# A change to a kernel

A Trainium2 kernel in raw Bass for eight cores. Each change is traced through the code before it is run; then its result is given, and at the end why.

## The inputs

From the reference program:

~~~python
kernel_name = 'mk_cond_seq_d4_seqx_r4_31fcd0'
~~~

The reference program's inputs, by name, type and shape, before any split over the cores:

~~~text
x: float32 [16, 256, 256]
cond_2048: float32 [16, 512]
mask_BxSx1_fk1: float32 [16, 256, 1]
mask_BxS_ff1: float32 [16, 256]
mask_BxS_ik0: int32 [16, 256]
L0_cond_ln_w: float32 [256]
L0_cond_ln_b: float32 [256]
L0_cond_Wq: float32 [256, 256]
L0_cond_bq: float32 [256]
L0_cond_Wk: float32 [256, 256]
L0_cond_bk: float32 [256]
L0_cond_Wv: float32 [256, 256]
L0_cond_bv: float32 [256]
L0_cond_W_emb: float32 [512, 512]
L0_cond_b_emb: float32 [512]
L0_cond_ln2_w: float32 [256]
L0_cond_ln2_b: float32 [256]
L0_cond_W_out: float32 [256, 256]
L0_cond_b_out: float32 [256]
L1_cond_norm_w: float32 [256]
L1_cond_norm_b: float32 [256]
L1_cond_q_w: float32 [256, 256]
L1_cond_q_b: float32 [256]
L1_cond_k_w: float32 [256, 256]
L1_cond_k_b: float32 [256]
L1_cond_v_w: float32 [256, 256]
L1_cond_v_b: float32 [256]
L1_cond_emb_w: float32 [512, 512]
L1_cond_emb_b: float32 [512]
L1_cond_sb_norm_w: float32 [256]
L1_cond_sb_norm_b: float32 [256]
L1_cond_out_w: float32 [256, 256]
L1_cond_out_b: float32 [256]
L2_cond_norm_scale: float32 [256]
L2_cond_norm_bias: float32 [256]
L2_cond_Wq: float32 [256, 256]
L2_cond_bq: float32 [256]
L2_cond_Wk: float32 [256, 256]
L2_cond_bk: float32 [256]
L2_cond_Wv: float32 [256, 256]
L2_cond_bv: float32 [256]
L2_cond_film_emb_W: float32 [512, 512]
L2_cond_film_emb_b: float32 [512]
L2_cond_film_norm_scale: float32 [256]
L2_cond_film_norm_bias: float32 [256]
L2_cond_film_out_W: float32 [256, 256]
L2_cond_film_out_b: float32 [256]
L3_cond_ln_g: float32 [256]
L3_cond_ln_b: float32 [256]
L3_cond_ada_w: float32 [768, 512]
L3_cond_ada_b: float32 [768]
L3_cond_in_proj_w: float32 [1024, 256]
L3_cond_conv_w: float32 [512, 4]
L3_cond_conv_b: float32 [512]
L3_cond_x_proj_w: float32 [96, 512]
L3_cond_dt_proj_w: float32 [512, 64]
L3_cond_dt_proj_b: float32 [512]
L3_cond_A_log: float32 [512, 16]
L3_cond_D_param: float32 [512]
L3_cond_out_proj_w: float32 [256, 512]
~~~

## The kernel

This version passes the check below. Parts that the changes do not touch are left out, as marked.

~~~python
from contextlib import ExitStack
import numpy as np
import concourse.bass as bass
from concourse import mybir
F32 = mybir.dt.float32
BF16 = mybir.dt.bfloat16
I32 = mybir.dt.int32
ALU = mybir.AluOpType
ACT = mybir.ActivationFunctionType
AX = mybir.AxisListType
P = 128
CORES = 8
B, T, D = 2, 256, 256
E = 512
TT = T // P
FT = D // P
KE = E // P
BT = B * T
EPS = 1e-5
LANES = range(B)
LINEAR_STEP = {0: 0, 2: 1}
HEADS = (8, 16, 16)
DI, N, RANK, TAPS = 2 * D, 16, 64, 4
MT = DI // P
# ... lines 25 to 27 left out
BLOCKS = BT // P
SH = HEADS[1]
DH = D // SH
# ... lines 31 to 45 left out
VECTORS = tuple((f"{n}{l}", FT) for l in range(3) for n in ("ln_w", "ln_b")) \
# ... lines 47 to 49 left out
    + (("conv", MT * TAPS), ("conv_b", MT), ("dt_b", MT), ("d", MT), ("a_log", MT * N),
       ("keep0", B * TT), ("keep1", B * TT))
VECTOR_COLUMNS = sum(w for _, w in VECTORS)
ROWS = {0: ("bq", "bv", "b_out"), 1: ("bv", "b_out"), 2: ("bq", "bv", "b_out")}
class Signal:
    def __init__(self, sem, per=1):
        self.sem, self.per = sem, per
    def nth(self, step, n):
        return step * self.per + n
class Turn(Signal):
    def __init__(self, sem, lane):
        super().__init__(sem, B)
# ... lines 62 to 64 left out
def wait(eng, signal, step, n=1):
    eng.wait_ge(signal.sem, signal.nth(step, n))
# ... lines 67 to 74 left out
def shaped(view, shape):
    names = "abcdef"[:len(shape)]
    sizes = dict(zip(names, shape))
    return view.rearrange(f"p ({' '.join(names)}) -> p {' '.join(names)}", **sizes)
class Cutter:
    def __init__(self, keep):
        self.keep, self.at = keep, {}
    def cut(self, store, shape, partitions=P):
# ... lines 83 to 86 left out
def stay_warm(pe, spare, ident, n):
    for _ in range(n):
        pe.matmul(spare[:, 0:P], ident[:], ident[:], start=True, stop=True)
class Persistent:
    def __init__(self, nc, ctx):
        def sb(name, shape, dt=F32):
            return ctx.enter_context(nc.sbuf_tensor(name, shape, dt))
        self.x = sb("x_rows", [P, B * TT, D])
        self.ident = sb("ident", [P, P])
        self.vectors = sb("vectors", [P, VECTOR_COLUMNS])
        self.col = columns_of(self.vectors)
        self.mod_scale = [sb(f"mod_scale{l}", [P, FT, B]) for l in range(4)]
        self.mod_shift = [sb(f"mod_shift{l}", [P, FT, B]) for l in range(4)]
        self.in_w = sb("in_w", [P, FT, 2 * DI])
        self.x_w = sb("x_w", [P, MT, XR])
        self.dt_w = sb("dt_w", [RANK, DI])
        self.gate = sb("gate", [P, B, D])
        self.out_w = sb("out_w", [P, MT, D])
        self.gated_out_w = sb("gated_out_w", [P, B, MT, D])
# ... lines 106 to 108 left out
        self.eps = sb("eps", [P, TT])
# ... lines 110 to 113 left out
        self.psum = ctx.enter_context(nc.psum_tensor("psum", [P, 8 * BT], F32))
        self.mamba_w_in = ctx.enter_context(nc.semaphore("mamba_w_in"))
        self.stored = ctx.enter_context(nc.semaphore("stored"))
def attention_layers(nc, ctx, a, keep):
# ... lines 118 to 122 left out
    def lanes_cut(store, *shape):
        return [cutter.cut(store, shape) for _ in LANES]
    def lanes(name, shape, dt=F32):
        return [sb(f"{name}_{p}", shape, dt) for p in LANES]
    def sem(name):
        return ctx.enter_context(nc.semaphore(name))
    def signals(name, per=1):
        return [Signal(sem(f"{name}_{p}"), per) for p in LANES]
    def turns(name):
        both = sem(f"{name}_by_lane")
        return [Turn(both, p) for p in LANES]
    x, ident, col = keep.x, keep.ident, keep.col
# ... lines 135 to 138 left out
    row = [{n: row_store[l][:, i, :] for i, n in enumerate(ROWS[l])} for l in range(3)]
    key_mask = [sb("key_mask0", [P, B, T]), None, sb("key_mask2", [P, B, T], I32)]
    keep2_raw = sb("keep2_raw", [P, B * TT], I32)
    keep2 = sb("keep2", [P, B * TT])
    keep_row = [col["keep0"], col["keep1"], keep2[:]]
    block_mask = [sb("block_mask0", [P, P]), None, sb("block_mask2", [P, P])]
    cond = sb("cond", [P, KE, B])
    cond_wide = sb("cond_wide", [P, KE, HEAD_ROWS])
    pick = sb("pick", [P, B])
    pick_wide = sb("pick_wide", [P, B, P])
    emb_rows = [sb(f"emb_rows{l}", [P, (3 if l == 3 else 2) * D]) for l in range(4)]
    emb = [sb(f"emb{l}", [P, 2 * FT, B]) for l in range(4)]
    gain = [sb(f"gain{l}", [P, FT, B]) for l in range(4)]
# ... lines 152 to 157 left out
    feats = lanes_cut("feats", FT, T)
    mask_bias = lanes("mask_bias", [P, T])
    k_feats = lanes_cut("linear", FT, T)
# ... lines 161 to 166 left out
    q_feats = lanes_cut("heads", FT, T)
# ... lines 168 to 171 left out
    mask_pad = lanes("mask_pad", [P, T])
    k_pad = lanes_cut("scores", GROUPS_OF_HEADS, T)
    q_pad = lanes_cut("scores", GROUPS_OF_HEADS, T)
# ... lines 175 to 179 left out
    probs = [t[:, at:at + HG * T].rearrange("p (h s t) -> p h s t", h=HG // 2, s=TT)
             for t, at in ((flat[0], HG * T), (flat[1], HG * T), (flat[2], 0), (flat[2], HG * T))]
    y_heads = [flat[p][:, 0:HG * T].rearrange("p (g t) -> p g t", t=T) for p in LANES]
# ... lines 183 to 185 left out
    def upper(bank):
        return bank[:, 512:1024]
    emb_bank = [upper(bank) for bank in (bank_b[1], bank_a[0], bank_b[1], bank_a[0])]
    emb_ps = [upper(bank)[:, 0:2 * FT * B].rearrange("p (m b) -> p m b", b=B)
              for bank in (bank_b[1], bank_b[1], bank_a[0], bank_b[1])]
    gate_bank = upper(bank_a[1])
    gate_ps = upper(bank_b[0]).rearrange("p (b d) -> p b d", b=B)
    key_slot, query_slot = [bank_a[0], bank_b[0]], [bank_b[0], bank_b[0]]
    def block_in(slot, m):
        return (upper(slot) if m else slot)[:, 0:T]
# ... lines 196 to 200 left out
    def by_feat(bank):
        return bank[:, 0:FT * T].rearrange("p (f t) -> p f t", f=FT)
    def by_row(bank):
        return bank[:, 0:TT * D].rearrange("p (t f) -> p t f", t=TT)
    def by_group(bank):
        return bank[:].rearrange("p (g t) -> p g t", g=GROUPS_OF_HEADS)
    def by_pair(bank):
        return bank[:].rearrange("p (h s t) -> p h s t", h=HG // 2, s=TT)
# ... lines 209 to 227 left out
        sem(n) for n in ("cond_ready", "emb_rowed", "emb_copied", "emb_done", "mod_step"))
    pad_made, key_prepared = turns("pad_made"), signals("key_prepared")
    gate_done, gate_ready, rate_step = (sem(n) for n in ("gate_done", "gate_ready", "rate_step"))
    N_FILLS = 3 * B
# ... lines 232 to 255 left out
    def turn_rows(pe, target, source, done):
# ... lines 257 to 259 left out
        last.then_inc(done.sem, 1)
    def project_rows(pe, target, source, weight, done):
# ... lines 262 to 265 left out
        last.then_inc(done.sem, 1)
    def project_feats(pe, bank, source, weight, done):
        for m in range(FT):
            for k in range(FT):
                last = pe.matmul(by_feat(bank)[:, m, :], weight[:, k, m * P:(m + 1) * P], source[:, k, :],
                                 start=(k == 0), stop=(k == FT - 1))
        last.then_inc(done.sem, 1)
# ... lines 273 to 359 left out
    def project_blocks(pe, p, target, n, done, blocks):
        for m in blocks:
# ... lines 362 to 364 left out
            last.then_inc(done[p].sem, 1)
    def head_rows(tile, j, g):
        return tile[j * HEAD_ROWS:(j + 1) * HEAD_ROWS, g, :]
    def scores(pe, slots, left, right, g, done):
# ... lines 369 to 373 left out
        last.then_inc(done.sem, 1)
# ... lines 375 to 473 left out
    def scalar_begin(act, l):
        for p in LANES:
            wait(act, x_turned[p], l)
            for f in range(FT):
                last = act.activation(feats[p][:, f, :], by_feat(bank_a[p])[:, f, :], ACT.Identity,
                                      bias=col[f"ln_b{l}"][:, f:f + 1], scale=col[f"ln_w{l}"][:, f:f + 1])
            last.then_inc(feats_ready[p].sem, 1)
    def scalar_end(act, l):
        act.wait_ge(mod_step, MOD_STEPS * (l + 1))
        for p in LANES:
            wait(act, h_turned[p], l)
            for f in range(FT):
                last = act.activation(feats[p][:, f, :], h_turn[l][p][:, f, :], ACT.Silu,
                                      bias=keep.mod_shift[l][:, f, p:p + 1], scale=keep.mod_scale[l][:, f, p:p + 1])
            last.then_inc(h_ready[p].sem, 1)
    def scalar_linear(act, l):
        i = LINEAR_STEP[l]
        act.activation(warm[:], keep.eps[:], ACT.Exp)
        for p in LANES:
            wait(act, k_masked[p], i)
            for f in range(FT):
                last = act.activation(k_feats[p][:, f, :], k_feats[p][:, f, :], ACT.Exp, bias=k_negmax[p][:, f:f + 1],
# ... lines 496 to 498 left out
        act.activation(q_rows[0][:], q_rows[0][:], ACT.Exp).then_inc(q_exp[0].sem, 1)
        if l == 2:
            scale_values(act, 0, l, v_rows[0], by_row(upper(bank_a[0])))
        for p in LANES:
            wait(act, k_turned[p], i)
            act.activation(k_rows[p][:], by_row(bank_b[p]), ACT.Copy).then_inc(k_ready[p].sem, 1)
        wait(act, q_shifted[1], i)
        act.activation(q_rows[1][:], q_rows[1][:], ACT.Exp).then_inc(q_exp[1].sem, 1)
        for p in LANES:
            wait(act, q_turned[p], i)
            act.activation(q_feats[p][:], by_feat(upper(bank_b[p])), ACT.Copy).then_inc(q_ready[p].sem, 1)
        if l == 0:
            act.activation(keep.decay_rate[:], col["a_log"], ACT.Exp).then_inc(rate_step, 1)
        act.activation(warm[:], keep.eps[:], ACT.Silu)
        if l == 0:
            copy_rows(act, 0)
    def scale_values(act, p, l, rows_out, source):
        wait(act, v_done[p], l)
        for t in range(TT):
            last = act.activation(rows_out[:, t], source[:, t], ACT.Copy, scale=keep_row[l][:, p * TT + t:p * TT + t + 1])
        last.then_inc(v_scaled[p].sem, 1)
    def copy_rows(act, l):
        act.wait_ge(emb_rowed, l + 1)
        last = act.activation(emb_rows[l][:, 0:2 * D], emb_bank[l], ACT.Copy)
        if l == 3:
            last = act.activation(emb_rows[l][:, 2 * D:3 * D], gate_bank[:, 0:D], ACT.Copy)
        last.then_inc(emb_copied, 1)
    def prepare_keys(act, p):
        wait(act, pad_made[p], 0)
        for g in range(GROUPS_OF_HEADS):
            act.activation(k_pad[p][:, g, :], mask_pad[p][:], ACT.Identity, bias=col["bk1"][:, g:g + 1],
                           scale=col["other_rows"][:, g % 2:g % 2 + 1]).then_inc(key_prepared[p].sem, 1)
    def scalar_softmax(act):
        for p in LANES:
            for g in range(GROUPS_OF_HEADS):
                wait(act, query_done[p], 0, g // 2 + 1)
                act.activation(q_pad[p][:, g, :], block_in(query_slot[p], g // 2), ACT.Identity, bias=col["bq1"][:, g:g + 1],
                               scale=col["data_rows"][:, g % 2:g % 2 + 1]).then_inc(query_ready[p].sem, 1)
            if p == 0:
                prepare_keys(act, 1)
        act.activation(warm[:], keep.eps[:], ACT.Exp)
        for p in LANES:
            scale_values(act, p, 1, v_heads[p][:, :, :, 0:DH], heads_of(by_row(value_slot[p])))
        for p in LANES:
            for u in range(PAIRS_OF_HEADS):
# ... lines 544 to 549 left out
                act.activation(probs[n % len(probs)], by_pair(score_ring[n % len(score_ring)]), ACT.Exp)\
                   .then_inc(exp_ready[p].sem, 1)
        wait(act, pv_done[1], 0, GROUPS_OF_HEADS)
        act.activation(y_heads[1][:, 2:4, :], by_group(head_slot)[:, 2:4, :], ACT.Copy).then_inc(yh_ready[1].sem, 1)
        act.activation(warm[:], keep.eps[:], ACT.Silu)
    def modulate(dve, l):
# ... lines 556 to 558 left out
        dve.tensor_tensor(emb[l][:], emb_ps[l], col[f"emb_b{l}"].unsqueeze(2).broadcast_to([P, 2 * FT, B]), ALU.add)\
           .then_inc(mod_step, 1)
        dve.wait_ge(mod_step, n + 1)
        dve.tensor_scalar(gain[l][:], emb[l][:, scale, :], 1.0, None, ALU.add).then_inc(mod_step, 1)
        dve.wait_ge(mod_step, n + 2)
        dve.tensor_tensor(keep.mod_scale[l][:], gain[l][:], col[f"mod_w{l}"].unsqueeze(2).broadcast_to([P, FT, B]),
                          ALU.mult).then_inc(mod_step, 1)
        dve.tensor_tensor(gain[l][:], gain[l][:], col[f"mod_b{l}"].unsqueeze(2).broadcast_to([P, FT, B]), ALU.mult)\
           .then_inc(mod_step, 1)
        dve.wait_ge(mod_step, n + 4)
        dve.tensor_tensor(keep.mod_shift[l][:], gain[l][:], emb[l][:, shift, :], ALU.add).then_inc(mod_step, 1)
    def row_stats(dve, p, source, done):
# ... lines 571 to 575 left out
        last.then_inc(done.sem, 1)
    def row_norm(dve, p, l, source, rstd_done, done):
        wait(dve, rstd_done, l)
        for t in range(TT):
            last = dve.tensor_scalar(rows[p][:, t, :], source[:, t, :], mean_var[p][:, t, 0:1], rstd[p][:, t:t + 1],
                                     ALU.subtract, ALU.mult)
        last.then_inc(done.sem, 1)
    def gpsimd_bias(pool, l):
        for p in LANES:
# ... lines 585 to 590 left out
            pool.tensor_tensor(v_bias[p][:], row[l]["bv"].unsqueeze(1).broadcast_to([P, TT, D]),
                               keep_row[l][:, p * TT:(p + 1) * TT].unsqueeze(2).broadcast_to([P, TT, D]), ALU.mult)\
                .then_inc(bias_kept[p].sem, 1)
    def gpsimd_values(pool, p, l, scaled, bias):
        wait(pool, v_scaled[p], l - 1)
        wait(pool, bias_kept[p], l)
        pool.tensor_tensor(scaled, scaled, bias, ALU.add).then_inc(v_ready[p].sem, 1)
# ... lines 598 to 603 left out
    def row_rstd(pool, p, l, stats_done, done, nth):
        wait(pool, stats_done, l)
        pool.tensor_tensor(rstd[p][:], mean_var[p][:, :, 1], keep.eps[:], ALU.add).then_inc(eps_added[p], 1)
        pool.wait_ge(eps_added[p], nth)
        pool.tensor_tensor(rstd[p][:], rstd[p][:], keep.minus_half[:], ALU.pow).then_inc(done.sem, 1)
# ... lines 609 to 611 left out
    def add_bias(dve, l):
        for p in LANES:
            dve.tensor_tensor(x_lane(p), x_lane(p), row[l]["b_out"].unsqueeze(1).broadcast_to([P, TT, D]), ALU.add)\
               .then_inc(bias_added[p].sem, 1)
    def add_x(dve, l, p):
        wait(dve, out_done[p], l)
        wait(dve, bias_added[p], l)
        dve.tensor_tensor(x_lane(p), h_out[l][p], x_lane(p), ALU.add).then_inc(x_ready[p].sem, 1)
# ... lines 620 to 626 left out
    def vector_end(dve, l):
# ... lines 628 to 644 left out
        if l == 0:
            dve.wait_ge(rate_step, 1)
            dve.tensor_scalar(keep.decay_rate[:], keep.decay_rate[:], -1.0, None, ALU.mult).then_inc(rate_step, 1)
        if l == 2:
# ... lines 649 to 651 left out
            dve.tensor_tensor(keep.gate[:], gate_ps, gate_b[:].unsqueeze(1).broadcast_to([P, B, D]), ALU.add)\
# ... lines 653 to 660 left out
    def vector_linear(dve, l):
# ... lines 662 to 669 left out
        for p in LANES:
            if l == 0:
                dve.tensor_scalar(mask_bias[p][:], key_mask[l][:, p, :], 1.0, 1e6, ALU.subtract, ALU.mult)\
                   .then_inc(mask_made[p].sem, 1)
            else:
                dve.tensor_scalar(mask_bias[p][:], key_mask[l][:, p, :], 1.0, -1e30, ALU.is_equal, ALU.mult)\
                   .then_inc(mask_made[p].sem, 1)
        for p in LANES:
            wait(dve, k_done[p], i)
            wait(dve, mask_made[p], i)
            for f in range(FT):
                last = dve.scalar_tensor_tensor(k_feats[p][:, f, :], by_feat(bank_b[p])[:, f, :],
                                                col[f"bk{l}"][:, f:f + 1], mask_bias[p][:], ALU.add, ALU.add)
# ... lines 683 to 685 left out
        for p in LANES:
            wait(dve, q_done[p], i)
            dve.tensor_tensor(q_rows[p][:], by_row(bank_a[p]), row[l]["bq"].unsqueeze(1).broadcast_to([P, TT, D]),
                              ALU.add).then_inc(q_read[p].sem, 1)
# ... lines 690 to 693 left out
            dve.tensor_tensor(by_head(q_rows[p][:], heads), by_head(q_rows[p][:], heads),
                              q_max[p][:, 0:n_q].unsqueeze(2).broadcast_to([P, n_q, dh]), ALU.subtract)\
               .then_inc(q_shifted[p].sem, 1)
            if p == 0:
                for lane in LANES:
                    wait(dve, k_exp[lane], i)
                    dve.reciprocal(k_sum[lane][:], k_sum[lane][:]).then_inc(k_inverted[lane].sem, 1)
                    if v_first:
                        wait(dve, k_inverted[lane], i)
                        for f in range(FT):
                            last = dve.tensor_scalar(k_feats[lane][:, f, :], k_feats[lane][:, f, :],
                                                     k_sum[lane][:, f:f + 1], None, ALU.mult)
                        last.then_inc(k_normed[lane].sem, 1)
        for p in (LANES if l == 0 else (1,)):
# ... lines 708 to 711 left out
            for t in range(TT):
                last = dve.scalar_tensor_tensor(v_rows[p][:, t, :], by_row(upper(bank_a[p]))[:, t, :],
                                                keep_row[l][:, p * TT + t:p * TT + t + 1], v_bias[p][:, t, :],
                                                ALU.mult, ALU.add)
            last.then_inc(v_ready[p].sem, 1)
        for p in LANES:
# ... lines 718 to 720 left out
            if v_first:
                last = dve.tensor_tensor(att[p][:], got, block_mask[l][:].unsqueeze(1).broadcast_to([P, FT, P]),
                                         ALU.mult)
            else:
                for f in range(FT):
                    last = dve.scalar_tensor_tensor(att[p][:, f, :], got[:, f, :], k_sum[p][:, f:f + 1],
                                                    block_mask[l][:], ALU.mult, ALU.mult)
            last.then_inc(att_ready[p].sem, 1)
        for p in LANES:
            wait(dve, q_exp[p], i)
            dve.tensor_reduce(q_rsum[p][:, 0:n_q], by_head(q_rows[p][:], heads), AX.X, ALU.add)\
# ... lines 732 to 734 left out
        for p in LANES:
            wait(dve, y_done[p], i)
            wait(dve, q_inverted[p], i)
            dve.tensor_tensor(by_head(y[p][:], heads), by_head(by_row(bank_b[p]), heads),
                              q_rsum[p][:, 0:n_q].unsqueeze(2).broadcast_to([P, n_q, dh]), ALU.mult)\
               .then_inc(y_ready[p].sem, 1)
    def pad_key_mask(dve):
        dve.wait_ge(mask_in[1], 16 * B)
        for p in LANES:
            dve.tensor_scalar(mask_pad[p][:], mask_pad[p][:], 1.0, 1e6, ALU.subtract, ALU.mult).then_inc(pad_made[p].sem, 1)
    def vector_softmax(dve):
        l = 1
        def keys(p):
            for g in range(GROUPS_OF_HEADS):
                wait(dve, key_done[p], 0, g // 2 + 1)
                wait(dve, key_prepared[p], 0, g + 1)
                dve.scalar_tensor_tensor(k_pad[p][:, g, :], block_in(key_slot[p], g // 2), col["data_rows"][:, g % 2:g % 2 + 1],
                                         k_pad[p][:, g, :], ALU.mult, ALU.add).then_inc(key_ready[p].sem, 1)
# ... lines 753 to 758 left out
        def shift_query(p):
            wait(dve, max_turned[p], 0)
            dve.tensor_tensor(q_pad[p][:], by_group(max_slot[p]), q_pad[p][:], ALU.add).then_inc(query_shifted[p].sem, 1)
# ... lines 762 to 778 left out
    def divide_heads(dve, p, half):
# ... lines 780 to 786 left out
        ins = dve.tensor_tensor(y[p][:, :, half * P:(half + 1) * P].rearrange("p t (h e) -> p t h e", e=DH),
                                got[:, :, 0:DH].rearrange("p (t h) e -> p t h e", t=TT),
                                rsum.rearrange("p (t h) -> p t h", t=TT).unsqueeze(3).broadcast_to([P, TT, SH // 2, DH]), ALU.mult)
        if half == 1:
            ins.then_inc(y_ready[p].sem, 1)
    def sync_program(sp):
# ... lines 793 to 810 left out
        sp.dma_start(keep.in_w[:], k_tiles(a["in_w"])).then_inc(keep.mamba_w_in, 16)
# ... lines 812 to 817 left out
    def gpsimd_program(pool):
        n = [0]
        def make(ins):
            n[0] += 1
            ins.then_inc(made, 1)
# ... lines 823 to 826 left out
        make(pool.memset(keep.eps[:], EPS))
        make(pool.memset(keep.minus_half[:], -0.5))
        for j in range(KE):
            pool.memset(cond_wide[:, j, B:HEAD_ROWS], 0.0).then_inc(filled, 1)
        make(pool.memset(pick[:], 0.0))
        for j in range(KE):
            make(pool.affine_select(out=pick[:], in_=pick[:], compare_op=ALU.not_equal, fill=1.0,
                                    base=-j * HEAD_ROWS, pattern=[[-1, B]], channel_multiplier=1))
        make(pool.tensor_copy(pick_wide[:], pick[:].unsqueeze(2).broadcast_to([P, B, P])))
        gpsimd_rstd(pool, 0, "x")
        for l in (0, 2):
            dh = D // HEADS[l]
            make(pool.memset(block_mask[l][:], 1.0))
            view = block_mask[l][:].rearrange("p (h e) -> p h e", e=dh)
            make(pool.affine_select(out=view, in_=view, compare_op=ALU.is_ge, fill=0.0, base=0,
                                    pattern=[[-dh, P // dh], [0, dh]], channel_multiplier=1))
            make(pool.affine_select(out=view, in_=view, compare_op=ALU.is_ge, fill=0.0, base=dh - 1,
# ... lines 844 to 847 left out
        wait(pool, bias_kept[B - 1], 0)
# ... lines 849 to 892 left out
    def scalar_program(act):
# ... lines 894 to 897 left out
        act.activation(cond_wide[:, :, 0:B], cond[:], ACT.Silu).then_inc(cond_ready, 1)
# ... lines 899 to 930 left out
TILE_GROUPS = (ENDS,
               ((TWO, 4, 2), (FOUR, 0, 4), (TWO, 10, 2), (FOUR, 6, 4), (TWO, 12, 2), (LOW, 14, 2)),
               ((HIGH, 12, 2), (TWO, 14, 2), (FOUR, 0, 4), (TWO, 4, 2), (FOUR, 6, 4), (TWO, 10, 2)),
               ENDS)
GROUPS = [(m,) + group for m in range(MT) for group in TILE_GROUPS[m]]
SPREADS = ((0, 4), (4, 2), (6, 4), (10, 2), (12, 4), (12, 2), (14, 2))
SHARES = {FOUR: (FOUR, LOW, HIGH), TWO: (TWO,), LOW: (FOUR, LOW), HIGH: (FOUR, HIGH)}
def first_state(g):
    return sum(count for _, _, _, count in GROUPS[0:g])
def scanned_first(g):
# ... lines 941 to 946 stand in the diff
def mamba(nc, ctx, a, keep, x_turned, out):
    l = 3
    ND, NH, NS = 6, 3, 3
    WHOLE_PAIRS = MT * PAIRS - TAIL // 2
    WHOLE = MT * N - TAIL
    cutter = Cutter(keep)
    def cut(store, *shape):
        return cutter.cut(store, shape)
    def sb(name, shape, dt=F32):
        return ctx.enter_context(nc.sbuf_tensor(name, shape, dt))
    def sem(name):
        return ctx.enter_context(nc.semaphore(name))
    col, ident, x = keep.col, keep.ident, keep.x
    feats = cut("w1_vo", FT, BT)
    u_act, z_act = cut("w1_padded", MT, BT), cut("emb_w0", MT, BT)
# ... lines 962 to 965 left out
    dt = [cut("emb_w2", BT) for _ in range(2)]
    dtu_t = [cut("emb_w2", BLOCKS, P) for _ in range(2)]
    b_t = sb("b_t", [P, BLOCKS, N])
    m_warm = sb("m_warm", [P, TT])
    spread = [cut("w0" if i < 4 else "y", BLOCKS, P) if i < 5 else sb(f"spread{i}", [P, BLOCKS, P]) for i in range(len(SPREADS))]
    decay = [cut("w2", BT) if i < 4 else sb(f"decay{i}", [P, BT]) for i in range(ND)]
    state = [cut("linear", 2, BT) for _ in range(NH)]
    seen = [cut("emb_w3", 2, BT) for _ in range(NS)]
    y_rows = cut("y", BLOCKS, P)
    y_gated = cut("heads", MT, BT)
    out_rows = cut("feats", B * TT, D)
    fours, twos = keep.psum[:, 0:4 * BT], keep.psum[:, 4 * BT:6 * BT]
    y_bank, front = shaped(keep.psum[:, 6 * BT:7 * BT], (BLOCKS, P)), keep.psum[:, 7 * BT:8 * BT]
# ... lines 979 to 996 stand in the diff
    dtu_turned, dtu_t_ready = sem("dtu_turned"), sem("dtu_t_ready")
    reset, decay_ready, inflow_done, state_ready, seen_ready = (
        sem(n) for n in ("reset", "decay_ready", "inflow_done", "state_ready", "seen_ready"))
    part_ready, part_seen, last_seen = sem("part_ready"), sem("part_seen"), sem("last_seen")
    skip_ready = sem("skip_ready")
# ... lines 1002 to 1007 stand in the diff
        return view.rearrange("p (b t) -> p b t", b=B)
    def block_columns(view, k):
        return view.rearrange("p (t k) -> p t k", k=BLOCKS)[:, :, k]
    def place_of(g):
        place = GROUPS[g][1]
        return {FOUR: fours, TWO: twos, LOW: fours[:, 0:2 * BT], HIGH: fours[:, 2 * BT:4 * BT]}[place]
    def inflow_view(s):
        g, n = STATES[s]
# ... lines 1016 to 1022 stand in the diff
            mask, shape = keep.row_mask4, [P, BLOCKS, QUARTER, 4]
        else:
            view = spread[i][:].rearrange("p k (t j) -> p k t j", j=2)
# ... lines 1026 to 1032 stand in the diff
        eng.tensor_tensor(dtu[:], dt[m % 2][:], u_act[:, m, :], ALU.mult).then_inc(dtu_ready, 1)
    PART_PAIRS = range(WHOLE_PAIRS, MT * PAIRS)
    def lane_columns(b):
        return slice(b * T, (b + 1) * T)
    def c_pair(q):
        n = STATES[2 * q][1]
        return c_rep[:, n:n + 2, :]
    def see_part(eng, b, q):
        at = lane_columns(b)
        return eng.tensor_tensor(seen[q % NS][:, :, at], state[q % NH][:, :, at], c_pair(q)[:, :, at], ALU.mult)
    def sync_program(sp):
# ... lines 1044 to 1049 left out
        for b in LANES:
            sp.wait_ge(out_ready, b + 1)
            sp.dma_start(out[b].rearrange("(t p) d -> p t d", p=P), out_rows[:, b * TT:(b + 1) * TT, :])\
              .then_inc(keep.stored, 16)
        sp.wait_ge(keep.stored, 16 * B)
    def gpsimd_program(pool):
        for j in range(ND):
            pool.memset(by_element(decay[j][:])[:, :, 0:1], 0.0).then_inc(reset, 1)
        pool.wait_ge(keep.mamba_w_in, 16 * 4)
        pool.wait_ge(conv_begun, 1)
        for b in LANES:
# ... lines 1061 to 1070 stand in the diff
                if q == WHOLE_PAIRS:
                    break
                if m == 0:
                    pool.wait_ge(c_in[j], 16)
                pool.wait_ge(state_ready, 2 * q + 2)
                if q >= NS:
                    pool.wait_ge(y_added, q - NS + 1)
                pool.tensor_tensor(seen[q % NS][:], state[q % NH][:], c_pair(q), ALU.mult)\
                    .then_inc(seen_ready, 1)
        for q in PART_PAIRS:
            pool.wait_ge(part_ready, 2 * (q - WHOLE_PAIRS) + 2)
            pool.wait_ge(y_added, q - NS + 1)
            see_part(pool, 0, q).then_inc(part_seen, 1)
    def tensor_program(pe):
        def project_in(out_tile, e, done):
            for k in range(FT):
                last = pe.matmul(out_tile, keep.in_w[:, k, e * P:(e + 1) * P], feats[:, k, :],
                                 start=(k == 0), stop=(k == FT - 1))
# ... lines 1089 to 1098 stand in the diff
              .then_inc(dbl_done, 1)
        def project_dt(m):
            if m >= 3:
                pe.wait_ge(y_ready, m - 2)
            pe.matmul(dt_bank(m), keep.dt_w[:, m * P:(m + 1) * P], dt_rows[:], start=True, stop=True)\
              .then_inc(dt_done, 1)
        def turn_b():
            for k in range(BLOCKS):
                last = pe.transpose(b_bank[:, k, :], block_columns(bc_rows[RANK:RANK + N, :], k),
                                    ident[RANK:RANK + N, RANK:RANK + N])
            last.then_inc(b_turned, 1)
        def turn_dtu(m):
            pe.wait_ge(dtu_ready, m + 1)
            for k in range(BLOCKS):
                last = pe.transpose(front[:, k * P:(k + 1) * P], block_columns(dtu[:], k), ident[:])
            last.then_inc(dtu_turned, 1)
# ... lines 1115 to 1121 stand in the diff
            rows_each = QUARTER if count == 4 else 2 * QUARTER
            for k in range(BLOCKS):
                for r in range(P // rows_each):
                    at = slice(r * rows_each, (r + 1) * rows_each)
                    tile = place_of(g)[:, r * BT:(r + 1) * BT]
                    target = tile.rearrange("p (t k j) -> p t k j", k=BLOCKS, j=count)[:, :, k, :]
                    last = pe.matmul(target, dtu_t[m % 2][at, k, :], spread[i][at, k, :], start=True, stop=True)
            last.then_inc(inflow_done, 1)
        def add_y(q):
            m, j = divmod(q, PAIRS)
# ... lines 1132 to 1137 stand in the diff
                    pe.matmul(y_bank[:, k, :], u_act[:, m, k * P:(k + 1) * P], ident[:], is_transpose=True,
                              start=(k == 0), stop=(k == BLOCKS - 1), skip_group_check=True)
            for i in range(2):
                for k in range(BLOCKS):
                    last = pe.matmul(y_bank[:, k, :], seen[q % NS][:, i, k * P:(k + 1) * P], ident[:], is_transpose=True,
                                     start=False, stop=(k == BLOCKS - 1), skip_group_check=True)
            last.then_inc(y_added, 1)
        def add_part(b, q):
            for i in range(2):
                for k in range(b * TT, (b + 1) * TT):
                    last = pe.matmul(y_bank[:, k, :], seen[q % NS][:, i, k * P:(k + 1) * P], ident[:], is_transpose=True,
                                     start=False, stop=True, skip_group_check=True)
            return last
        def turn_y(m):
# ... lines 1152 to 1155 left out
            for k in range(BLOCKS):
                last = pe.matmul(front[:, k * P:(k + 1) * P], y_rows[:, k, :], ident[:], is_transpose=True,
# ... lines 1158 to 1165 left out
        def project_out(b, m):
            for t in range(TT):
                last = pe.matmul(out_bank[b][:, t, :], y_gated[:, m, b * T + t * P:b * T + (t + 1) * P],
                                 keep.gated_out_w[:, b, m, :], start=(m == 0 and t == 0),
                                 stop=(m == MT - 1 and t == TT - 1), skip_group_check=True)
            if m == MT - 1:
                last.then_inc(out_done, 1)
        pe.wait_ge(keep.mamba_w_in, 16 * 4)
        for b in LANES:
            pe.wait_ge(feats_ready, b + 1)
# ... lines 1176 to 1194 stand in the diff
                if m + 1 == MT and n == 4:
                    turn_y(m - 1)
                for g in group_at(s):
                    if g + 1 < len(GROUPS):
                        make_inflow(g + 1)
# ... lines 1200 to 1208 stand in the diff
                else:
                    if n == 8:
                        pe.wait_ge(gated, B)
                        pe.wait_ge(y_ready, 3)
                    if n in (8, 9, 10):
                        project_out(0, n - 8)
                    if n == 12:
                        pe.wait_ge(state_ready, N * m + 12)
                    if n in (12, 13, 14):
                        project_out(1, n - 12)
        for i, q in enumerate(PART_PAIRS):
# ... lines 1220 to 1235 left out
    def scalar_program(act):
        def soften(m, part):
            bias = col["dt_b"][:, m:m + 1]
            if part == 0:
                act.wait_ge(dt_done, m + 1)
                act.activation(soft[:], dt_bank(m), ACT.Abs, bias=bias).then_inc(soft_step, 1)
                if m > 0:
                    act.activation(dt_bank(m), dt_bank(m), ACT.Relu, bias=bias).then_inc(relu_ready, 1)
            if part == 1:
                act.wait_ge(soft_step, 3 * m + 1)
                act.activation(soft[:], soft[:], ACT.Exp, scale=-1.0).then_inc(soft_step, 1)
            if part == 2:
                act.wait_ge(soft_step, 3 * m + 2)
                act.activation(soft[:], soft[:], ACT.Ln, bias=1.0).then_inc(soft_step, 1)
        def copy_dtu(m):
            act.wait_ge(dtu_turned, m + 1)
            act.activation(dtu_t[m % 2][:].rearrange("p k d -> p (k d)"), front[:], ACT.Copy).then_inc(dtu_t_ready, 1)
        def copy_y(m):
            act.wait_ge(y_added, PAIRS * (m + 1))
            act.activation(y_rows[:], y_bank[:], ACT.Copy).then_inc(y_copied, 1)
        def copy_y_last(b):
            blocks = slice(b * TT, (b + 1) * TT)
            act.wait_ge(y_added, WHOLE_PAIRS + 1 + b)
            act.activation(y_rows[:, blocks, :], y_bank[:, blocks, :], ACT.Copy).then_inc(y_copied, 1)
        def make_skip(m):
            act.activation(u_act[:, m, :], u_act[:, m, :], ACT.Copy, scale=col["d"][:, m:m + 1]).then_inc(skip_ready, 1)
        for b in LANES:
            wait(act, x_turned[b], l)
            for f in range(FT):
# ... lines 1265 to 1295 stand in the diff
                act.wait_ge(reset, ND)
            for n in range(N):
                s = m * N + n
                if s >= ND:
                    act.wait_ge(state_ready, s - ND + 1)
# ... lines 1301 to 1335 stand in the diff
               .then_inc(relu_ready, 1)
        def make_dt(m):
            dve.wait_ge(soft_step, 3 * m + 3)
            dve.wait_ge(relu_ready, m + 1)
            dve.tensor_tensor(dt[m % 2][:], dt_bank(m), soft[:], ALU.add).then_inc(dt_ready, 1)
        def scan(m, n):
            s = m * N + n
            for g in group_at(s):
                dve.wait_ge(inflow_done, g + 1)
            dve.wait_ge(decay_ready, s + 1)
            if n % 2 == 0 and s // 2 >= NH:
                dve.wait_ge(seen_ready, s // 2 - NH + 1)
            dve.tensor_tensor_scan(state[s // 2 % NH][:, n % 2, :], decay[s % ND][:], inflow_view(s), 0.0,
                                   ALU.mult, ALU.add).then_inc(state_ready, 1)
        def scan_part(b, n):
            s, at = (MT - 1) * N + n, lane_columns(b)
            if b == 0:
                for g in group_at(s):
                    dve.wait_ge(inflow_done, g + 1)
                dve.wait_ge(decay_ready, s + 1)
                if n % 2 == 0:
                    dve.wait_ge(seen_ready, s // 2 - NH + 1)
            dve.tensor_tensor_scan(state[s // 2 % NH][:, n % 2, at], decay[s % ND][:, at], inflow_view(s)[:, at], 0.0,
# ... lines 1359 to 1378 stand in the diff
                if 0 < m < MT - 1 and n == 14:
                    finish_y(m - 1)
        for b in LANES:
            for n in range(N - TAIL, N):
                scan_part(b, n)
        dve.wait_ge(part_ready, 2 * TAIL)
        dve.wait_ge(c_in[PAIRS - 1], 16)
# ... lines 1386 to 1391 stand in the diff
                              z_act[:, MT - 1, lane_columns(b)], ALU.mult).then_inc(lane_ready, 1)
        for b in LANES:
            dve.wait_ge(out_done, b + 1)
            dve.tensor_tensor(out_rows[:, b * TT:(b + 1) * TT, :], x[:, b * TT:(b + 1) * TT, :], out_bank[b], ALU.add)\
               .then_inc(out_ready, 1)
    return sync_program, gpsimd_program, tensor_program, scalar_program, vector_program
def network(nc, a, out):
    with ExitStack() as ctx:
        keep = Persistent(nc, ctx)
        x_turned, first = attention_layers(nc, ctx, a, keep)
        last = mamba(nc, ctx, a, keep, x_turned, out)
        with nc.Block() as block:
            @block.sync
            def _(sp):
# ... lines 1406 to 1408 left out
            def _(pool):
# ... lines 1410 to 1412 left out
            def _(pe):
# ... lines 1414 to 1416 left out
            def _(act):
# ... lines 1418 to 1420 left out
            def _(dve):
# ... lines 1422 to 1424 left out
def kernel(**inputs):
# ... lines 1426 to 1428 left out
    arrays = [{} for _ in range(CORES)]
# ... lines 1430 to 1434 left out
    def split(name, layout=lambda v: v):
        return [layout(given[name][c * B:(c + 1) * B]) for c in range(CORES)]
    def columns(v):
        return v.reshape(-1, P).T
    layer = [
        dict(zip(("ln_w", "ln_b", "q", "bq", "k", "bk", "v", "bv", "out", "b_out", "emb_w", "emb_b", "mod_w", "mod_b"),
                 (given[f"L{l}_cond_{n}"] for n in names)))
        for l, names in enumerate((
# ... lines 1443 to 1458 left out
    def padded_mask(m):
        rows = np.ones((len(m), HG, HEAD_ROWS, T), m.dtype)
        for g in range(2):
            rows[:, :, mask_row(g)] = m[:, None]
        return rows.reshape(len(m), P, T)
# ... lines 1464 to 1467 left out
    ssm = {n: given[f"L3_cond_{n}"] for n in ("ln_g", "ln_b", "ada_w", "ada_b", "in_proj_w", "conv_w", "conv_b", "x_proj_w",
                                              "dt_proj_w", "dt_proj_b", "A_log", "D_param", "out_proj_w")}
    vector = {f"{n}{l}": columns(layer[l][n]) for l in range(3) for n in ("ln_w", "ln_b", "emb_b", "mod_w", "mod_b")}
    vector.update(bk0=columns(layer[0]["bk"]), bk2=columns(layer[2]["bk"]), bq1=columns(pad_bias["bq"]),
                  bk1=columns(pad_bias["bk"]), data_rows=columns(which.reshape(-1)), other_rows=columns(1 - which.reshape(-1)))
    vector.update(emb_b3=columns(ssm["ada_b"][0:2 * D]), mod_w3=columns(ssm["ln_g"]), mod_b3=columns(ssm["ln_b"]),
                  conv=ssm["conv_w"].reshape(MT, P, TAPS).transpose(1, 0, 2).reshape(P, MT * TAPS),
                  conv_b=columns(ssm["conv_b"]), dt_b=columns(ssm["dt_proj_b"]), d=columns(ssm["D_param"]),
                  a_log=ssm["A_log"].reshape(MT, P, N).transpose(1, 0, 2).reshape(P, MT * N))
    keep_rows = {"keep0": split("mask_BxSx1_fk1", columns), "keep1": split("mask_BxS_ff1", columns)}
    vectors = [np.concatenate([keep_rows[n][c] if n in keep_rows else vector[n] for n, _ in VECTORS], axis=1)
               for c in range(CORES)]
    a = {
# ... lines 1481 to 1488 left out
        "emb_w": [tensor(f"emb_w{l}", [layer[l]["emb_w"] if l < 3 else ssm["ada_w"].T]) for l in range(4)],
# ... lines 1490 to 1493 left out
        "in_w": tensor("in_proj", [ssm["in_proj_w"].T]), "x_w": tensor("x_proj", [ssm["x_proj_w"].T]),
        "dt_w": tensor("dt_proj", [ssm["dt_proj_w"].T]), "out_w": tensor("out_proj", [ssm["out_proj_w"].T]),
        "c_dram": nc.dram_tensor("c_rows", (N, BT), F32).ap(),
    }
    out = nc.dram_tensor("out", (B, T, D), F32, kind="ExternalOutput").ap()
# ... lines 1499 to 1501 left out
~~~

## The check

Each version is built for the chip and then run in the instruction-level simulator with its race detector on. The run must end, and the outputs must be finite and agree with the reference within bounds. A version can fail by a data race, a semaphore race, a deadlock, NaN or inf, wrong values, a read of memory that it has not written, or a refusal by the build. The simulator fills memory that was never written with NaN and refuses most reads of bytes that still belong to an earlier tile.

## Change 1, to the kernel above

~~~diff
--- before.py
+++ after.py
@@ -941,6 +941,7 @@
     earlier = [i for i in range(g) if GROUPS[i][1] in SHARES[GROUPS[g][1]]]
     return first_state(earlier[-1] + 1) if earlier else 0
 STATES = [(g, GROUPS[g][2] + j) for g in range(len(GROUPS)) for j in range(GROUPS[g][3])]
+DVE_SPREADS, POOL_SPREADS = (1, 2), (0, 3, 4, 5, 6)
 PAIRS = N // 2
 LAG = 2
 TAIL = 4
@@ -979,18 +980,17 @@
     def bank(i):
         return fours[:, i * BT:(i + 1) * BT] if i < 4 else twos[:, (i - 4) * BT:(i - 3) * BT]
     feat_bank = fours[:, 0:2 * BT].rearrange("p (b f t) -> p b f t", b=B, f=FT)
-    x_bank = [bank(2), bank(3), bank(4), bank(5)]
-    z_bank = [bank(0), bank(1), bank(2), bank(3)]
     dbl_bank = y_bank[:].rearrange("p k d -> p (k d)")
+    z_bank = [bank(0), dbl_bank, front, front]
     b_bank = bank(5)[:, 0:BLOCKS * N].rearrange("p (k n) -> p k n", n=N)
     lane_bank = [bank(4)[:, 0:T], dbl_bank[:, 0:T]]
     out_bank = [half.rearrange("p (t d) -> p t d", d=D) for half in (front, bank(5))]
     gated, feats_ready = sem("gated"), sem("m_feats_ready")
-    x_done, z_done, conv_begun, conv_step, conv_ready = (
-        sem(n) for n in ("x_done", "z_done", "conv_begun", "conv_step", "conv_ready"))
+    x_done, z_done, conv_begun, conv_step, z_kept = (
+        sem(n) for n in ("x_done", "z_done", "conv_begun", "conv_step", "z_kept"))
     u_ready, z_ready = sem("u_ready"), sem("z_ready")
     dbl_done, bc_copied = sem("dbl_done"), sem("bc_copied")
-    b_turned, b_ready, spread_ready = sem("b_turned"), sem("b_ready"), sem("spread_ready")
+    b_turned, b_ready, pool_spread, dve_spread = sem("b_turned"), sem("b_ready"), sem("pool_spread"), sem("dve_spread")
     c_out, c_in = sem("c_out"), [sem(f"c_in{j}") for j in range(N // 2)]
     dt_done, soft_step, relu_ready, dt_ready, dtu_ready = (
         sem(n) for n in ("dt_done", "soft_step", "relu_ready", "dt_ready", "dtu_ready"))
@@ -1002,6 +1002,16 @@
     y_added, y_copied, y_summed, y_ready = sem("y_added"), sem("y_copied"), sem("y_summed"), sem("y_ready")
     lane_summed, lane_ready = sem("lane_summed"), sem("lane_ready")
     out_done, out_ready = sem("m_out_done"), sem("m_out_ready")
+    X_PIECES = [(m, b) for b in LANES for m in (0, 1)] + [(2, None), (3, None)]
+    CONV_ORDER = [(piece, late) for b in LANES for late in range(1, TAPS) for piece in X_PIECES[2 * b:2 * b + 2]] \
+        + [(X_PIECES[4 + i], late) for i, late in ((0, 1), (0, 2), (1, 1), (0, 3), (1, 2), (1, 3))]
+    CONV_DONE = {m: max(i for i, (piece, _) in enumerate(CONV_ORDER) if piece[0] == m) + 1 for m in range(MT)}
+    def x_piece(m, b):
+        return bank(2 + m) if b is None else bank(2 + b)[:, m * T:(m + 1) * T]
+    def u_piece(m, b):
+        return u_act[:, m, :] if b is None else u_act[:, m, b * T:(b + 1) * T]
+    def taps_of(view, b):
+        return by_element(view) if b is None else view.unsqueeze(1)
     def dt_bank(m):
         return bank(4) if m == 0 else front[:]
     def by_element(view):
@@ -1016,7 +1026,7 @@
         return place_of(g).rearrange("p (t j) -> p t j", j=GROUPS[g][3])[:, :, s - first_state(g)]
     def group_at(s):
         return [g for g in range(len(GROUPS)) if first_state(g) == s]
-    def spread_b(eng, i):
+    def spread_b(eng, i, done):
         first, count = SPREADS[i]
         if count == 4:
             view = spread[i][:].rearrange("p k (t j) -> p k t j", j=4)
@@ -1026,7 +1036,7 @@
             mask, shape = keep.row_mask2, [P, BLOCKS, 2 * QUARTER, 2]
         eng.tensor_tensor(view, b_t[:, :, first:first + count].unsqueeze(2).broadcast_to(shape),
                           mask[:].unsqueeze(1).unsqueeze(3).broadcast_to(shape), ALU.mult)\
-           .then_inc(spread_ready, 1)
+           .then_inc(done, 1)
     def make_dtu(eng, m):
         eng.wait_ge(dt_ready, m + 1)
         eng.wait_ge(u_ready, m + 1)
@@ -1061,10 +1071,10 @@
             pool.tensor_tensor(keep.gated_out_w[:, b], keep.out_w[:],
                                keep.gate[:, b, :].unsqueeze(1).broadcast_to([P, MT, D]), ALU.mult).then_inc(gated, 1)
         pool.wait_ge(b_ready, 1)
-        for i in range(len(SPREADS)):
-            if i == 1:
+        for i in POOL_SPREADS:
+            if i == POOL_SPREADS[1]:
                 pool.wait_ge(dtu_ready, 1)
-            spread_b(pool, i)
+            spread_b(pool, i, pool_spread)
         for m in range(MT):
             for j in range(PAIRS):
                 q = m * PAIRS + j
@@ -1089,10 +1099,9 @@
             last.then_inc(done, 1)
         def project_lane(b, m):
             for k in range(FT):
-                last = pe.matmul(x_bank[m][:, b * T:(b + 1) * T], keep.in_w[:, k, m * P:(m + 1) * P],
+                last = pe.matmul(x_piece(m, b), keep.in_w[:, k, m * P:(m + 1) * P],
                                  feats[:, k, b * T:(b + 1) * T], start=(k == 0), stop=(k == FT - 1))
-            if b == B - 1:
-                last.then_inc(x_done, 1)
+            last.then_inc(x_done, 1)
         def project_dbl(m):
             pe.wait_ge(u_ready, m + 1)
             pe.matmul(dbl_bank[0:XR, :], keep.x_w[:, m, :], u_act[:, m, :], start=(m == 0), stop=(m == MT - 1))\
@@ -1115,7 +1124,10 @@
         def make_inflow(g):
             m, _, first, count = GROUPS[g]
             i = SPREADS.index((first, count))
-            pe.wait_ge(spread_ready, i + 1)
+            if i in DVE_SPREADS:
+                pe.wait_ge(dve_spread, DVE_SPREADS.index(i) + 1)
+            else:
+                pe.wait_ge(pool_spread, POOL_SPREADS.index(i) + 1)
             pe.wait_ge(dtu_t_ready, m + 1)
             if scanned_first(g) > 0:
                 pe.wait_ge(state_ready, scanned_first(g))
@@ -1132,6 +1144,8 @@
             pe.wait_ge(seen_ready, q + 1)
             if j == 0 and m > 0:
                 pe.wait_ge(y_copied, m)
+            if q == 0:
+                pe.wait_ge(z_kept, 1)
             if j == 0:
                 pe.wait_ge(skip_ready, m + 1)
                 for k in range(BLOCKS):
@@ -1176,19 +1190,19 @@
             for m in (0, 1):
                 project_lane(b, m)
         for m in (2, 3):
-            project_in(x_bank[m], m, x_done)
-        for m in (0, 1):
-            project_in(z_bank[m], MT + m, z_done)
-        for m in range(MT):
+            project_in(x_piece(m, None), m, x_done)
+        project_dbl(0)
+        project_in(z_bank[0], MT, z_done)
+        for m in (1, 2, 3):
             project_dbl(m)
         pe.wait_ge(bc_copied, 1)
         project_dt(0)
         turn_b()
-        for m in (2, 3):
-            project_in(z_bank[m], MT + m, z_done)
+        project_in(z_bank[1], MT + 1, z_done)
         turn_dtu(0)
-        pe.wait_ge(z_ready, MT)
+        pe.wait_ge(z_ready, 1)
         make_inflow(0)
+        project_in(z_bank[2], MT + 2, z_done)
         for m in range(MT):
             for n in range(N):
                 s = m * N + n
@@ -1200,9 +1214,14 @@
                 if n % 2 == 0 and s // 2 >= LAG:
                     add_y(s // 2 - LAG)
                 if m + 1 < MT:
-                    if n == 1:
+                    if m == 0 and n == 0:
+                        pe.wait_ge(z_kept, 2)
+                        project_in(z_bank[3], MT + 3, z_done)
+                    if n == (3 if m == 0 else 1):
+                        if m == 0:
+                            pe.wait_ge(z_kept, 3)
                         project_dt(m + 1)
-                    if n == 9:
+                    if n == (11 if m == 0 else 9):
                         turn_dtu(m + 1)
                     if m > 0 and n == 12:
                         turn_y(m - 1)
@@ -1265,31 +1284,39 @@
                 last = act.activation(feats[:, f, b * T:(b + 1) * T], feat_bank[:, b, f, :], ACT.Identity,
                                       bias=keep.mod_shift[l][:, f, b:b + 1], scale=keep.mod_scale[l][:, f, b:b + 1])
             last.then_inc(feats_ready, 1)
-        for m in range(MT):
-            act.wait_ge(x_done, m + 1)
-            act.activation(u_act[:, m, :], x_bank[m], ACT.Identity, bias=col["conv_b"][:, m:m + 1],
+        def first_tap(i):
+            m, b = X_PIECES[i]
+            act.wait_ge(x_done, i + 1)
+            act.activation(u_piece(m, b), x_piece(m, b), ACT.Identity, bias=col["conv_b"][:, m:m + 1],
                            scale=col["conv"][:, m * TAPS + TAPS - 1:m * TAPS + TAPS]).then_inc(conv_begun, 1)
         def make_u(m):
-            act.wait_ge(conv_ready, m + 1)
+            act.wait_ge(conv_step, CONV_DONE[m])
             act.activation(u_act[:, m, :], u_act[:, m, :], ACT.Silu).then_inc(u_ready, 1)
         def make_z(m):
             act.wait_ge(z_done, m + 1)
             act.activation(z_act[:, m, :], z_bank[m], ACT.Silu).then_inc(z_ready, 1)
-        for m in (0, 1):
-            make_u(m)
-        for m in (0, 1):
-            make_z(m)
-        for m in (2, 3):
-            make_u(m)
+        def keep_z(m):
+            act.wait_ge(z_done, m + 1)
+            act.activation(z_act[:, m, :], z_bank[m], ACT.Copy).then_inc(z_kept, 1)
+        def gate_kept_z():
+            act.wait_ge(z_kept, 3)
+            act.activation(z_act[:, 1:4, :], z_act[:, 1:4, :], ACT.Silu).then_inc(z_ready, 1)
+            act.activation(m_warm[:], keep.eps[:], ACT.Exp)
+        for i in range(5):
+            first_tap(i)
+        make_u(0)
+        first_tap(5)
+        make_u(1)
+        make_u(2)
+        make_z(0)
+        make_u(3)
         act.activation(m_warm[:], keep.eps[:], ACT.Exp)
         soften(0, 0)
         act.wait_ge(b_turned, 1)
         act.activation(b_t[:], b_bank, ACT.Copy).then_inc(b_ready, 1)
         for part in (1, 2):
             soften(0, part)
-        for m in (2, 3):
-            make_z(m)
-        copy_dtu(0)
+        keep_z(1)
         for m in range(MT):
             act.wait_ge(dt_ready, m + 1)
             if m == 0:
@@ -1301,35 +1328,40 @@
                 act.activation(by_element(decay[s % ND][:])[:, :, 1:T], by_element(dt[m % 2][:])[:, :, 1:T], ACT.Exp,
                                scale=keep.decay_rate[:, m * N + STATES[s][1]:m * N + STATES[s][1] + 1]).then_inc(decay_ready, 1)
                 if m + 1 < MT:
-                    if n in (5, 6, 8):
-                        soften(m + 1, (5, 6, 8).index(n))
-                    if n == 14:
+                    steps = (7, 8, 9) if m == 0 else (5, 6, 8)
+                    if n in steps:
+                        soften(m + 1, steps.index(n))
+                    if m == 1 and n == 11:
+                        gate_kept_z()
+                    if n == (12 if m == 1 else 14):
                         copy_dtu(m + 1)
                     if n == 15:
                         make_skip(m + 1)
-                if m == 0 and n == 2:
+                if m == 0 and n == 1:
+                    copy_dtu(0)
+                if m == 0 and n == 3:
+                    keep_z(2)
                     make_skip(0)
+                if m == 0 and n == 5:
+                    keep_z(3)
                 if m > 0 and n == 7:
                     copy_y(m - 1)
         for b in LANES:
             copy_y_last(b)
     def vector_program(dve):
-        for pair in range(0, MT, 2):
-            for tap in range(TAPS - 2, -1, -1):
-                late = TAPS - 1 - tap
-                for m in (pair, pair + 1):
-                    if late == 1:
-                        dve.wait_ge(conv_begun, m + 1)
-                    else:
-                        dve.wait_ge(conv_step, 2 * pair + 2 * (late - 2) + (m - pair) + 1)
-                    view = by_element(u_act[:, m, :])[:, :, late:T]
-                    ins = dve.scalar_tensor_tensor(view, by_element(x_bank[m])[:, :, 0:T - late],
-                                                   col["conv"][:, m * TAPS + tap:m * TAPS + tap + 1], view,
-                                                   ALU.mult, ALU.add)
-                    if tap == 0:
-                        ins.then_inc(conv_ready, 1)
-                    else:
-                        ins.then_inc(conv_step, 1)
+        done = {}
+        for i, (piece, late) in enumerate(CONV_ORDER):
+            m, b = piece
+            if late == 1:
+                dve.wait_ge(conv_begun, X_PIECES.index(piece) + 1)
+            else:
+                dve.wait_ge(conv_step, done[piece])
+            tap = TAPS - 1 - late
+            view = taps_of(u_piece(m, b), b)[:, :, late:T]
+            dve.scalar_tensor_tensor(view, taps_of(x_piece(m, b), b)[:, :, 0:T - late],
+                                     col["conv"][:, m * TAPS + tap:m * TAPS + tap + 1], view,
+                                     ALU.mult, ALU.add).then_inc(conv_step, 1)
+            done[piece] = i + 1
         def make_relu(m):
             dve.wait_ge(soft_step, 1)
             dve.tensor_scalar(dt_bank(m), dt_bank(m), col["dt_b"][:, m:m + 1], 0.0, ALU.add, ALU.max)\
@@ -1359,20 +1391,23 @@
                                    ALU.mult, ALU.add).then_inc(part_ready, 1)
         def finish_y(m):
             dve.wait_ge(y_summed, m + 1)
+            dve.wait_ge(z_ready, 1 if m == 0 else 2)
             dve.tensor_tensor(y_gated[:, m, :], front[:], z_act[:, m, :], ALU.mult).then_inc(y_ready, 1)
         dve.wait_ge(dbl_done, MT)
         dve.tensor_copy(xr_rows[:], dbl_bank[0:XR, :]).then_inc(bc_copied, 1)
         make_relu(0)
         make_dt(0)
         make_dtu(dve, 0)
+        for i in DVE_SPREADS:
+            spread_b(dve, i, dve_spread)
         for m in range(MT):
             for n in range(N):
                 if m * N + n == WHOLE:
                     break
                 scan(m, n)
-                if m + 1 < MT and n == 6:
+                if m + 1 < MT and n == (9 if m == 0 else 6):
                     make_dt(m + 1)
-                if m + 1 < MT and n == 7:
+                if m + 1 < MT and n == (10 if m == 0 else 7):
                     make_dtu(dve, m + 1)
                 if m == MT - 1 and n == 6:
                     finish_y(m - 1)
@@ -1386,6 +1421,7 @@
         dve.wait_ge(y_added, MT * PAIRS - NS)
         for q in PART_PAIRS:
             see_part(dve, 1, q).then_inc(last_seen, 1)
+        dve.wait_ge(z_ready, 2)
         for b in LANES:
             dve.wait_ge(lane_summed, b + 1)
             dve.tensor_tensor(y_gated[:, MT - 1, lane_columns(b)], lane_bank[b],
~~~

### Trace

1. Hunks in order.
- `DVE_SPREADS`/`POOL_SPREADS` added.
- `x_bank` is removed. `z_bank` becomes bank 0, bank 6 (`dbl_bank`, also `y_bank`), and `front` (bank 7) twice. `conv_ready` is dropped, `z_kept` is added, and `spread_ready` is split in two.
- `X_PIECES`, `CONV_ORDER`, `CONV_DONE`, `x_piece`, `u_piece`, `taps_of` are added.
- `spread_b` takes its semaphore as an argument, and Pool makes spreads 0, 3, 4, 5, 6.
- `project_lane` writes `x_piece(m, b)` and increments `x_done` on every call.
- `make_inflow` waits on the split counts. `add_y(0)` waits for `z_kept` 1.
- The PE prologue is reordered, and z3, dt and dtu slots move in m = 0.
- ACT: `first_tap`, `keep_z` and `gate_kept_z` are added, and slots move.
- DVE: the conv loop goes by pieces, spreads 1 and 2 are made there, `finish_y` waits on `z_ready`, and so does the last gating.

2. Convolution counts. `X_PIECES` = (0,0), (1,0), (0,1), (1,1), (2,None), (3,None), which is PE's order of `project_lane` followed by `project_in` for 2 and 3. `x_done` therefore runs 1..6 and `first_tap(i)` waits i+1. `CONV_ORDER` has 6 + 6 + 6 = 18 entries. `CONV_DONE` is 11 for m=0 (index 10), 12 for m=1, 16 for m=2 and 18 for m=3. Each later tap waits for its own previous tap through `done[piece]`.
Can ACT block itself by calling `make_u(0)` before `first_tap(5)`? It needs 11 steps, while DVE first needs `conv_begun` 6 at index 14. No cycle. Pool's `conv_begun` wait of 1 is still met.

3. Banks of the pieces. `bank(2 + b)[:, m * T:(m + 1) * T]` with T = 256 gives (0,0) bank 2 columns 0..255, (1,0) bank 2 columns 256..511, and (0,1), (1,1) the halves of bank 3. A bank holds 512 fp32 values, so two pieces share each bank. In the old version each m had its own bank, and `x_done` came only after both lanes had been written into it.
First trip: PE runs the k=0 and k=1 matmuls of (0,0), and `last.then_inc(x_done, 1)` gives 1. With no wait between, PE goes on to `project_lane(0, 1)`, writing bank 2 columns 256..511. ACT in `first_tap(0)` passes `act.wait_ge(x_done, i + 1)` at 1 and reads bank 2 columns 0..255.
Does anything order that read against PE's next two matmuls? ACT waits only for 1, and PE's next wait is `feats_ready` for lane 1, which comes after both pieces of lane 0. Nothing does. The columns are disjoint, but all partitions and the bank are shared. The Trainium skill's PSUM page says that a TensorE write and a ScalarE read in one bank × quadrant at once raise a collision, disjoint columns included, and that the hardware does not arbitrate.

4. The same place for ACT against DVE. After `conv_begun` reaches 1, DVE's first tap reads `x_piece(0, 0)` in bank 2. ACT moves to `first_tap(1)`, waits only for `x_done` 2 and reads bank 2 columns 256..511. No semaphore orders DVE's read against that ACT read. Two readers on different engines collide as well, by the same page. Bank 3 repeats both pairs: PE (1,1) against `first_tap(2)`, and DVE (0,1) against `first_tap(3)`. By contrast, pieces 4 and 5 own banks 4 and 5 alone, and DVE waits for `conv_begun` there.

5. The z banks. z0 in bank 0: PE got there after both `feats_ready` values, so `feat_bank` has been read. z1 in bank 6 follows `pe.wait_ge(bc_copied, 1)`, so `dbl_bank` has been copied. `add_y(0)` writes bank 6 after `z_kept` 1. z2 in bank 7 follows `make_inflow(0)`, which waits for `dtu_t_ready` 1, the end of `copy_dtu(0)`'s read. z3 waits for `z_kept` 2, and `project_dt(1)` waits for 3. All ordered.

6. Deadlock in m = 0. `make_inflow(0)` needs `copy_dtu(0)`, which ACT now issues after decay n=1. Decays 0 to 5 need only `dt_ready` and `reset`, so they do not depend on scans. `keep_z(2)` at n=3 needs z2, which PE issues after `make_inflow(0)`. PE at n=0 waits for `z_kept` 2, given at ACT n=3. `keep_z(3)` at n=5 needs z3, which PE issues next. Then `soften(1, ·)` runs at 7, 8, 9, `make_dt(1)` follows scan 9, `make_dtu` follows scan 10, and `turn_dtu(1)` comes at PE n=11. `copy_dtu(1)` at ACT n=14 needs `state_ready` 9. It unwinds, apart from lines at 1200 and nearby that are left out.

7. DVE spreads. `spread_b(dve, i, dve_spread)` reads `b_t` without waiting for `b_ready`. Could `b_t` be unwritten? `make_dt(0)` waited for `soft_step` 3, incremented by the Ln issued after the `b_t` copy on ACT, whose queue the skill calls strict FIFO. Ordered, as the code's own use of the last instruction's increment assumes. Spread 1 has count 2 and spread 2 count 4, with inputs in SBUF starting on partition 0 as far as printed. The row masks' maker is left out. `DVE_SPREADS.index(i) + 1` matches the order of issue, and so does the Pool index.

8. z gating. `gate_kept_z` waits for `z_kept` 3 at m=1, n=11 and gives `z_ready` 2. `finish_y(0)` at m=1, n=14 needs 1, and later users need 2. `make_skip(0)` at n=3 follows the dtu transpose, so `dtu` was already made from the unscaled `u_act`. `add_y(0)` still waits for `skip_ready` 1. No fault.

9. Weighing. Counts, z banks, spreads and slots hold on the printed lines. The standing fault is bank 2: PE's write of piece (1,0) is unordered with ACT's read of piece (0,0), and DVE's tap is unordered with ACT's next first tap. It is met at the very start of the mamba convolution and is likely on every schedule, since PE continues into the same bank as soon as it releases the reader. The columns themselves do not overlap, so what remains open is whether the detector judges by bank. The forecast is a PSUM bank conflict reported as a data race.

Verdict before the run: it fails with a data race (chance of passing: 27 in 100).

### Result

The version failed with a data race.

~~~text
PsumBankConflict: PSUM bank conflict (core 0): Activation READ(psum) and the earlier PE WRITE(psum) both use PSUM bank 2, partitions 0-31, and nothing orders them: the earlier instruction is PE instruction #510 and engine Activation is only synchronized with PE instructions through #508.
Prior Instruction I-993 :  PE Matmult out=[dt.float32@psum_set+1280:[[4096, 128], [1, 256]]] in=[dt.float32@store_w1_vo_set+512:[[1024, 128], [1, 256]], dt.float32@in_w_set+1152:[[2048, 128], [1, 128]]] start_tensor_calc=False stop_tensor_calc=True tile_size=(128, 128) tile_position=(0, 0)  update:S[x_done]++1
Current Instruction I-1917 : ACT Activation out=[dt.float32@store_w1_padded_set:[[2048, 128], [1, 256]]] in=[dt.float32@psum_set+1024:[[4096, 128], [1, 256]], dt.float32@vectors_set+76:[[160, 128], [1, 1]], dt.float32@vectors_set+63:[[160, 128], [1, 1]], 0] func=ActivationFunctionType.Identity  update:S[conv_begun]++1
~~~

## Why change 1 failed

Another version passed the same check. Against the failing version:

~~~diff
--- before.py
+++ after.py
@@ -981,7 +981,7 @@
         return fours[:, i * BT:(i + 1) * BT] if i < 4 else twos[:, (i - 4) * BT:(i - 3) * BT]
     feat_bank = fours[:, 0:2 * BT].rearrange("p (b f t) -> p b f t", b=B, f=FT)
     dbl_bank = y_bank[:].rearrange("p k d -> p (k d)")
-    z_bank = [bank(0), dbl_bank, front, front]
+    z_bank = [bank(2), dbl_bank, front, front]
     b_bank = bank(5)[:, 0:BLOCKS * N].rearrange("p (k n) -> p k n", n=N)
     lane_bank = [bank(4)[:, 0:T], dbl_bank[:, 0:T]]
     out_bank = [half.rearrange("p (t d) -> p t d", d=D) for half in (front, bank(5))]
@@ -1007,7 +1007,7 @@
         + [(X_PIECES[4 + i], late) for i, late in ((0, 1), (0, 2), (1, 1), (0, 3), (1, 2), (1, 3))]
     CONV_DONE = {m: max(i for i, (piece, _) in enumerate(CONV_ORDER) if piece[0] == m) + 1 for m in range(MT)}
     def x_piece(m, b):
-        return bank(2 + m) if b is None else bank(2 + b)[:, m * T:(m + 1) * T]
+        return bank(m - 2) if b is None else bank(2 + 2 * b + m)[:, 0:T]
     def u_piece(m, b):
         return u_act[:, m, :] if b is None else u_act[:, m, b * T:(b + 1) * T]
     def taps_of(view, b):
~~~

`x_piece` returned `bank(2 + b)[:, m * T:(m + 1) * T]`, so pieces (0,0) and (1,0) were the two 256-column halves of bank 2, and each `project_lane` call now increments `x_done`. PE finishes (0,0), raises `x_done` to 1, and with no wait between goes on to (1,0). `first_tap(0)` waits only for 1.

The message shows this pair. The PE write is at `psum_set+1280`, which is 1024 + 256, and updates `x_done`. The ACT read is at `psum_set+1024` and updates `conv_begun`. ACT is synchronized through #508, while the write is #510. The columns are disjoint, but the bank is the same.

The earlier kernel gave each m its own `x_bank[m]` and raised `x_done` only at `b == B - 1`, so no reader started while its bank was still being written.

The repair, `bank(2 + 2 * b + m)[:, 0:T]`, gives the four lane pieces banks 2 to 5, and the pieces of m = 2 and 3 banks 0 and 1. `z_bank[0]` moves to `bank(2)`, because bank 0 now holds a piece whose taps may be unread. Bank 2 is free there, since `project_dbl(0)` waits for `u_ready` 1, hence 11 conv steps. This is a cure.

The rule is the skill's PSUM page, with the message: two engines in one bank × quadrant collide, disjoint columns included. An overlap on a chip can return wrong reads and error 1004 (not run).

The trace in hindsight. The forecast was right. Step 3 decided it: it named PE's write of (1,0) against ACT's `first_tap(0)` read of (0,0) in bank 2, which is the pair in the message.

One remark in step 6 is false: lines 1200 to 1208 are not left out, since they stand in the diff. Its conclusion that the slots unwind holds, because the passing version keeps those lines and ends.

The result settles step 9's doubt: between two engines the detector judges by bank × quadrant, not by column. Step 4's second fault, DVE's tap of (0,0) against ACT's `first_tap(1)`, likely real but not named by the message, is gone from the passing version, as are the bank 3 pairs, because each piece has its own bank. Step 7 noted that the maker of the row masks was left out; the repaired version passes with it unchanged.

To carry over. When a change splits a matmul result into pieces that are signalled one by one, check which PSUM bank each piece lies in. A reader released by one piece must not share a bank × quadrant with an unordered write of the next, or with another engine's unordered read, even at disjoint columns.
